# A change to a kernel

A Trainium2 kernel in raw Bass. Each change is traced through the code before it is run; then its result is given, and at the end why.

## The inputs

From the reference program:

~~~python
kernel_name = 'mk_gnn_preln_d4_gnn_r16_e114c2'
~~~

The reference program's inputs, by name, type and shape:

~~~text
x: float32 [6250, 128]
src: int32 [100000]
dst: int32 [100000]
edge_attr_128: float32 [100000, 128]
edge_attr_3: float32 [100000, 3]
edge_weight: float32 [100000]
L0_gnn_W_self: float32 [128, 128]
L0_gnn_W_neigh: float32 [128, 128]
L0_gnn_bias: float32 [128]
L1_gnn_W1: float32 [128, 128]
L1_gnn_b1: float32 [128]
L1_gnn_W2: float32 [128, 128]
L1_gnn_b2: float32 [128]
L1_gnn_W3: float32 [128, 128]
L1_gnn_b3: float32 [128]
L2_gnn_W_agg: float32 [3, 128, 128]
L2_gnn_W_root: float32 [3, 128, 128]
L2_gnn_b: float32 [3, 128]
L3_gnn_W1: float32 [128, 128]
L3_gnn_as1: float32 [128]
L3_gnn_ad1: float32 [128]
L3_gnn_We1: float32 [3, 128]
L3_gnn_ae1: float32 [128]
L3_gnn_b1: float32 [128]
L3_gnn_g1: float32 [128]
L3_gnn_be1: float32 [128]
L3_gnn_W2: float32 [128, 128]
L3_gnn_as2: float32 [128]
L3_gnn_ad2: float32 [128]
L3_gnn_We2: float32 [3, 128]
L3_gnn_ae2: float32 [128]
L3_gnn_b2: float32 [128]
L3_gnn_g2: float32 [128]
L3_gnn_be2: float32 [128]
L3_gnn_W3: float32 [128, 128]
L3_gnn_as3: float32 [128]
L3_gnn_ad3: float32 [128]
L3_gnn_We3: float32 [3, 128]
L3_gnn_ae3: float32 [128]
L3_gnn_b3: float32 [128]
L3_gnn_g3: float32 [128]
L3_gnn_be3: float32 [128]
~~~

## The kernel

This version passes the check below. Parts that the changes do not touch are left out, as marked.

~~~python
from contextlib import ExitStack
import numpy as np
import concourse.bass as bass
from concourse import mybir
ALU = mybir.AluOpType
ACT = mybir.ActivationFunctionType
F32 = mybir.dt.float32
I32 = mybir.dt.int32
BF16 = mybir.dt.bfloat16
I16 = mybir.dt.int16
U16 = mybir.dt.uint16
AX = mybir.AxisListType
P = 128
N, E, D = 6250, 100000, 128
NT = -(-N // P)
# ... lines 16 to 22 left out
ET = 784
# ... lines 24 to 26 left out
ITERS = ET // BT
# ... lines 28 to 30 left out
TB = 112
NB = ET // TB
ACCW = 6400
SROWS = E - (P - 1) * ET
BIGPOS = float(1 << 20)
# ... lines 36 to 59 left out
PW = 512
PIECES = EPAD // PW
DIST_SLOTS = 3
SAGE = (0, 2, 3, 4)
# ... lines 64 to 66 left out
WN = 8
MASKW = NT * WN
WINDOWS = ET
STEPS = ET + WINDOWS - 1
SLABW = 64
SLABS = WINDOWS * WN // SLABW
SLAB_WORDS = NT * SLABW
LOAD_REGS = 8
# ... lines 75 to 81 stand in the diff
UNITS = NT // UNIT_TILES
# ... lines 83 to 88 stand in the diff
        def sb(name, shape, dt=F32):
            return ctx.enter_context(nc.sbuf_tensor(name, shape, dt))
        def sem(name):
            return ctx.enter_context(nc.semaphore(name))
        def sems(name, n):
            return [sem(f"{name}{i}") for i in range(n)]
        def dram(name, shape, dt=F32):
            return nc.dram_tensor(name, shape, dt, kind="Internal").ap()
# ... lines 97 to 106 left out
        dst_tiles = dram("dst_tiles", (P, ET), I32)
        adjacency = dram("adjacency", (P, SLABS * SLAB_WORDS))
        X = sb("X", [P, NT * D])
        H = sb("H", [P, ACCW])
        GT = sb("GT", [P, 2 * NT * D])
        G, T = GT[:, 0:NT * D], GT[:, NT * D:2 * NT * D]
# ... lines 113 to 115 left out
        iota_coli = sb("iota_coli", [P, 1], I32)
        src_t = sb("src_t", [P, ET], I32)
# ... lines 118 to 120 left out
        shared = sb("shared", [P, 2 * ET + 2 * PW])
# ... lines 122 to 124 left out
        seg0_row = sb("seg0_row", [1, ET], I32)
        vecs = sb("vecs", [P, 20 * D])
        mats = sb("mats", [P, 14 * D])
        iota_row = sb("iota_row", [P, D])
        iota_col = sb("iota_col", [P, 1])
        iota_int = sb("iota_int", [P, D], I32)
        ident = sb("ident", [P, P])
        before = sb("before", [P, P])
        ones = sb("ones", [P, P])
        ones_bf = sb("ones_bf", [3, P], BF16)
# ... lines 135 to 143 left out
        rank0_row = sb("rank0_row", [1, NT], I32)
        firstpos = sb("firstpos", [P, NT], I32)
        lastpos = sb("lastpos", [P, NT], I32)
        rcount = sb("rcount", [P, NT])
        small = sb("small", [P, 8 * NT])
# ... lines 149 to 156 left out
        PS = ctx.enter_context(nc.psum_tensor("PS", [P, 8 * 512], F32))
        iota_ps = PS[:, 8 * 512 - D:8 * 512]
        def bank(b, w=512):
# ... lines 160 to 192 left out
        def stat_at(c):
            at = 2560 + c % 2 * 512
# ... lines 195 to 197 left out
        def turned_at(k, c):
            if k == 2:
                at = 1536 + c % 2 * 512
            else:
                at = 2048 if k in SAGE else 2560 + c % 2 * 512
            return PS[:, at:at + width(c)]
        def product_at(k, c):
            if k == 2:
                at = 2560 + c % 2 * 512
            else:
                at = 2560 if k in SAGE else c % 2 * 512
# ... lines 209 to 211 left out
        def wide_products(c):
            at = c % 2 * 1024
# ... lines 214 to 286 left out
        first = wide(T, 1)
        prod = wide(T, 2)
        scan_rows = onehot.rearrange("p a b -> p (a b)")
        filt = wide(H, 2)
        def real(i):
            return not isinstance(i, int) or 0 <= i < ITERS
        def wait(eng, semaphore, count):
            if not isinstance(count, int) or count > 0:
                eng.wait_ge(semaphore, count)
# ... lines 296 to 302 left out
        dst_i, src_i, ew = scan_tmp(G, 0).bitcast(I32), scan_tmp(G, 5).bitcast(I32), scan_tmp(G, 4)
        dst_f, dst_t, first_s = scan_tmp(G, 1), scan_tmp(G, 2), scan_tmp(G, 3)
        w0, w1, w2, cut_s, lo_s = scan_tmp(G, 6), scan_tmp(G, 7), scan_tmp(G, 4), scan_tmp(G, 1), scan_tmp(G, 0)
        bf = G[:, 5 * ET:8 * ET].bitcast(BF16).rearrange("p (q e) -> p q e", q=6)
        lo_bf = G[:, 4 * ET:4 * ET + ET // 2].bitcast(BF16)
        dst_ti = scan_tmp(G, 3).bitcast(I32)
        def by_tile(i):
            return T[0:TB, i * NB * P:(i + 1) * NB * P]
        dst_bi, src_bi = by_tile(0).bitcast(I32), by_tile(1).bitcast(I32)
# ... lines 312 to 316 left out
        wprod = H[:, 0:9 * D]
        def blocks_of(ap):
            return ap.rearrange("p (b c) -> p b c", c=P)
        def two_banks(base):
            return PS[:, base:base + 4 * TB], PS[:, base + 512:base + 512 + 3 * TB]
        def block_at(base, b):
            o = base + b // 4 * 512 + b % 4 * TB
            return slice(o, o + TB)
# ... lines 325 to 328 left out
        Gs = [scan_tmp(G, i) for i in range(8)]
        Hs = [scan_tmp(H, i) for i in range(4)]
        turned = H[0:TB, 4 * ET:4 * ET + NB * P]
        back = H[:, ACCW - 2 * GROUP_WORDS:ACCW]
        at_f = G[:, ET:3 * ET].rearrange("p (j c) -> p j c", c=2)
        at_l = H[:, 0:2 * ET].rearrange("p (j c) -> p j c", c=2)
        hot_bf = onehot.rearrange("p a b -> p (a b)")[:, 0:BE // 2].bitcast(BF16)\
            .rearrange("p (h a b) -> p h a b", h=2, b=D)
        scalars3 = G[:, 0:2 * NT].rearrange("p (t c) -> p t c", c=2)
        nd3 = nd[:].rearrange("p (t c) -> p t c", c=2)
        attr_att = acc[:, 0:3 * ET]
        attr3 = attr_att.rearrange("p (j c) -> p j c", c=3)
        als_n, ald_n, self_n, amax_n, exs_n, rden_n = (small[:, i * NT:(i + 1) * NT] for i in range(6))
        mean_var = small[:, 6 * NT:8 * NT].rearrange("p (t c) -> p t c", c=2)
        rstd_n, shift_n = norm[:, 0:NT], norm[:, NT:2 * NT]
        key_t, slo_t = shared[:, 0:ET], shared[:, ET:2 * ET]
        int_a, int_b = shared[:, 2 * ET:2 * ET + PW].bitcast(I32), shared[:, 2 * ET + PW:2 * ET + 2 * PW].bitcast(I32)
# ... lines 346 to 367 stand in the diff
            j = i % (RING // 2)
            if i % RING < RING // 2:
                at = 2 * ET + j * MASKW // 2
                return shared[:, at:at + MASKW // 2].bitcast(BF16)
            return cut_rows[:, j * MASKW:(j + 1) * MASKW]
        def slab(q):
            return H[:, q % 2 * SLAB_WORDS:(q % 2 + 1) * SLAB_WORDS]
        def steps_by(c):
            return max(0, -(-STEPS * (c - STEP_FROM + 1) // (NG - STEP_FROM)))
        def nslabs(c):
            return min(SLABS, (c + 1) * CW // SLABW) - c * CW // SLABW
        def slot_of(n):
            r = n % SLOTS
            of = RO.rearrange("p a b -> p (a b)") if r == SLOTS - 1 else GT[:, r * UNIT_WORDS:(r + 1) * UNIT_WORDS]
            return of[:, 0:UNIT_WORDS].rearrange("p (s h d) -> p s h d", h=UNIT_TILES, d=SLABW)
# ... lines 383 to 499 left out
        edges_counted = sem("edges_counted")
        tiles_compared = sem("tiles_compared")
        tables_ready = sem("tables_ready")
        masked = sem("masked")
        stepped = sem("stepped")
        evacuated = sem("evacuated")
        slabs_moved = sem("slabs_moved")
# ... lines 507 to 542 left out
            def step(ins, s=own):
                count[s] = count.get(s, 0) + 1
                ins.then_inc(s, 1)
                eng.wait_ge(s, count[s])
# ... lines 547 to 550 left out
        def _(sp):
            sp.wait_ge(pads_set, 1)
            def load(signal, to, of):
                sp.dma_start(to, of).then_inc(signal, 16)
            def edges_by_tile(q, to, name):
                head, to = (NB - 1) * TB * P, blocks_of(to)
# ... lines 557 to 605 left out
            def late_inputs():
# ... lines 607 to 610 left out
                for l in range(3):
                    load(loads, we_bc[:, l * 3 * D:(l + 1) * 3 * D],
                         a[f"L3_gnn_We{l + 1}"].rearrange("(o c) f -> o (c f)", o=1).broadcast_to([P, 3 * D]))
                    load(loads, ae_bc[:, l * D:(l + 1) * D], a[f"L3_gnn_ae{l + 1}"].unsqueeze(0).broadcast_to([P, D]))
# ... lines 615 to 620 left out
            def distances(p):
                wait(sp, z_ready[0], p - DIST_SLOTS + 1)
                n = min(PW, E - p * PW)
                sp.dma_start(dist_slot(p)[:, 0:n], a["edge_weight"][p * PW:p * PW + n].unsqueeze(0).broadcast_to([P, n]))\
                    .then_inc(dist_in[p % DIST_SLOTS], 16)
            def store_softs(p):
                sp.wait_ge(soft_made, p + 1)
                sp.dma_start(soft_rows[:, p * PW:(p + 1) * PW], soft_slot(p)).then_inc(soft_stored[p % 2], 16)
# ... lines 629 to 640 left out
            def first_softs(i, h):
                wait(sp, z_ready[1], i * 2 + h - 1)
                hold(sp)
                sp.dma_start(half(soft, h), soft_rows[:, ds(i * BE + h * HE, HE)]).then_inc(soft_in[h], 16)
            def attributes(i, h):
                wait(sp, msg_ready, i * 2 + h - 1)
                e = i * BE + h * HE
                tiles = HT if not isinstance(i, int) else min(HT, (E - e) // P)
                sp.dma_start(half(attr, h)[:, 0:tiles * D].rearrange("p (t f) -> p t f", f=D),
                             a["edge_attr_128"][ds(e, tiles * P), :].rearrange("(t p) f -> p t f", p=P))\
# ... lines 651 to 655 left out
            def store_products(i, h):
                if real(i):
                    sp.wait_ge(scan_copied, i * 2 + h + 1)
                    sp.dma_start(prod_rows[ds(i * BE + h * HE, HE), :].rearrange("(t p) f -> p t f", p=P),
                                 half(scan_rows, h).rearrange("p (t f) -> p t f", f=D)).then_inc(prod_stored[h], 16)
            def product_transfers(i):
                for h in range(2):
                    attributes(i, h)
                    if real(i + 1):
                        first_softs(i + 1, h)
                    store_products(i - 2 + h, 1 - h)
                    wait(sp, keep_bc, i * 2 + h - 1)
                    hold(sp)
                    sp.dma_start(half(cut_row, h), flat_bf[0:6, ds(i * BE + h * HE, HE)]).then_inc(cut_in_row[h], 16)
            def store_chunk(k, c, rows3):
                rows_of = slice(tiles_of(c)[0] * P, (tiles_of(c)[-1] + 1) * P)
# ... lines 672 to 681 stand in the diff
            def load_units(k):
                for c in range(NCH):
                    for u in range(UNITS):
                        n = ((k - 3) * NCH + c) * UNITS + u
                        if n == 0:
                            sp.wait_ge(nodes_ready, turn[2] * NCH + UNITS)
                        elif n == 1:
                            sp.wait_ge(nodes_ready, (turn[2] + 1) * NCH)
                            sp.wait_ge(h_chunks, 3 * NCH + 2)
                        elif n == 2:
                            sp.wait_ge(h_chunks, 3 * NCH + 9)
                        elif n >= SLOTS:
                            sp.wait_ge(units_used, n - SLOTS + 1)
                        of = adjacency[:, c * CH * 2 * SLAB_WORDS:(c * CH * 2 + nslabs(c)) * SLAB_WORDS]\
                            .rearrange("p (s h d) -> p s h d", h=NT, d=SLABW)
                        sp.dma_start(slot_of(n)[:, 0:nslabs(c)],
                                     of[:, :, u * UNIT_TILES:(u + 1) * UNIT_TILES, :]).then_inc(units_in[n % SLOTS], 16)
            for k in range(K):
# ... lines 700 to 702 left out
                if k == 2:
                    sp.dma_start(key_t.bitcast(I32), dst_tiles).then_inc(slabs_moved, 16)
# ... lines 705 to 709 left out
                if k in GAT:
# ... lines 711 to 713 left out
                    with sp.Fori(0, ITERS) as i:
                        for h in range(2):
                            sp.wait_ge(lo_bc[h], i + l * ITERS)
                            sp.dma_start(lo_row[:, h * 1024:(h + 1) * 1024], flat_bf[6:7, ds(i * BE + h * 1024, 1024)])\
# ... lines 718 to 729 left out
                    sp.dma_start(al_flat.rearrange("(b t c) -> t b c", t=TB, c=P),
# ... lines 731 to 734 left out
                    sp.dma_start(G[:, ET:3 * ET], at_first.rearrange("(p j) c -> p (j c)", p=P)).then_inc(first_ld, 16)
# ... lines 736 to 738 left out
                    sp.dma_start(turned.rearrange("p (b c) -> p b c", c=P),
                                 ex_flat.rearrange("(b t c) -> t b c", t=TB, c=P)).then_inc(ex_loaded, 16)
                    sp.wait_ge(last_in, l + 1)
                    sp.dma_start(at_last.rearrange("(p j) c -> p (j c)", p=P), H[:, 0:2 * ET]).then_inc(last_st, 16)
# ... lines 743 to 745 left out
                    sp.dma_start(G, perm_rows).then_inc(perm_loaded, 16)
                    for g in range(SG // 2, SG):
                        take_back(g)
                if k == 0:
# ... lines 750 to 757 left out
                    sp.dma_start(perm_rows, G).then_inc(perm_stored, 16)
                if k == 2:
                    store_slabs()
                    sp.dma_start(G, perm_rows).then_inc(perm_loaded, 16)
# ... lines 762 to 784 left out
        def _(pool):
# ... lines 786 to 794 left out
            def at(idx):
                return bass.IndirectOffsetOnAxis(idx, 0)
            for k in GATHERED:
                pool.wait_ge(table_stored, 16 * table_parts[k])
                def gathers(i, h):
                    if k == 1:
                        wait(pool, msg_ready, i * 2 + h - 1)
                    else:
                        wait(pool, multiplied[h], i + turn[k] * ITERS)
# ... lines 804 to 851 left out
        def _(s):
# ... lines 853 to 857 left out
            def copy_turned(k, c):
                s.wait_ge(p_turned, c + 1 + k * NCH)
                wait(s, p_product, c + k * NCH - 1)
                nc.scalar.activation(mid_at(c), turned_at(k, c), ACT.Copy).then_inc(p_copied, 1)
            n_inverse = 0
            def deviation(x, to, by_log=False):
# ... lines 864 to 866 left out
                if by_log:
                    step(nc.scalar.activation(to, x, ACT.Ln, bias=col(EPSC)))
                    nc.scalar.activation(to, to, ACT.Exp, scale=-0.5).then_inc(inverse_ready, 1)
                else:
                    nc.scalar.activation(to, x, ACT.Sqrt, bias=col(EPSC)).then_inc(inverse_ready, 1)
# ... lines 872 to 883 left out
            rank0 = [s.alloc_register(f"rank0_{j}") for j in range(CH)]
            def copy_windows(k, c):
                done = turn[k] * NCH
                n = len(tiles_of(c))
                s.load(rank0[0:n], rank0_row[0:1, c * CH:c * CH + n])
                first = [s.snap(r, min_val=0, max_val=ACCW - D) for r in rank0[0:n]]
                wait(s, ranks_ready, done + c - 1)
                for j in range(n):
                    last = nc.scalar.activation(rows[:, c % 2 * HT + j, :], acc[:, ds(first[j], D)], ACT.Copy)
                last.then_inc(windows_copied, 1)
            def copy_ranks(k):
                done = turn[k] * NCH
# ... lines 896 to 900 left out
                for c in range(NCH):
                    if c + 1 < NCH:
                        copy_windows(k, c + 1)
                    s.wait_ge(ranks_ready, done + c + 1)
                    wait(s, nodes_ready, done + c - 1)
                    nc.scalar.activation(by_rank_stage(c), by_rank(c), ACT.Copy).then_inc(ranks_copied, 1)
                    after_ranks(k, c - 2)
                for c in range(NCH - 2, NCH + 1):
                    after_ranks(k, c)
                if k in GAT:
                    deviation(var_col, scale_col)
            def after_ranks(k, c):
                if k == 0:
                    normalize(k + 1, c)
            def normalize(k, c):
                if 0 <= c < NCH:
# ... lines 917 to 940 stand in the diff
                for c in range(NCH):
                    copy_turned(k, c)
                    s.wait_ge(units_used, (done + c + 1) * UNITS)
                    wait(s, means_ready, done + c - 1)
                    nc.scalar.activation(sums_sb(c), sums_at(c), ACT.Copy).then_inc(sums_copied, 1)
                    if k == 4:
                        normalize(5, c - 1)
                if k == 4:
                    for c in range(NCH - 1, NCH + 1):
                        normalize(5, c)
            def copy_perm(m):
# ... lines 952 to 955 left out
                nc.scalar.activation(G[:, m * PERM_BLOCKS * D:m * PERM_BLOCKS * D + w], perm_ps[:, 0:w], ACT.Copy)\
                    .then_inc(perm_copied, 1)
            def softplus_products():
                copy_turned(1, 0)
                for c in range(NCH):
# ... lines 961 to 963 left out
                    step(nc.scalar.activation(flat(G, c), flat(G, c), ACT.Exp))
                    nc.scalar.activation(flat(G, c), flat(G, c), ACT.Ln, bias=1.0).then_inc(ln_out, 1)
# ... lines 966 to 968 left out
            def product_slot(i, h):
                scan_copy(*((i, 0) if h else (i - 1, 1)))
                if real(i + 1):
                    m = (i + 1) * 2 + h
                    s.wait_ge(z_ready[1], m + 1)
                    wait(s, soft_ready, m - 1)
                    hold(s)
                    to = half(lnp, h)
                    nc.scalar.activation(to, banks(h), ACT.Relu, bias=bias_cols[:, 3:4], scale=-1.0).then_inc(clamped, 1)
                    s.wait_ge(clamped, m + 1)
                    nc.scalar.activation(to, to, ACT.Exp, bias=col(THIRTY), scale=-1.0).then_inc(exp_done, 1)
                    s.wait_ge(exp_done, m + 1)
                    nc.scalar.activation(to, to, ACT.Ln, bias=1.0).then_inc(ln_done[1], 1)
# ... lines 982 to 985 left out
            def first_logs(p):
                s.wait_ge(z_ready[0], p + 1)
                wait(s, soft_made, p - 1)
                to = log_slot(p)
                step(nc.scalar.activation(to, filter_bank(p), ACT.Relu, bias=bias_cols[:, 2:3], scale=-1.0))
                step(nc.scalar.activation(to, to, ACT.Exp, bias=col(THIRTY), scale=-1.0))
                nc.scalar.activation(to, to, ACT.Ln, bias=1.0).then_inc(ln_done[0], 1)
# ... lines 993 to 1020 left out
            def scan_copy(i, h):
                if real(i):
                    s.wait_ge(scan_turned, i * 2 + h + 1)
                    wait(s, prod_stored[h], i * 16)
                    hold(s)
                    nc.scalar.activation(half(scan_rows, h), banks(2 + h), ACT.Copy).then_inc(scan_copied, 1)
# ... lines 1027 to 1066 left out
        def _(pe):
            mm, tr = nc.tensor.matmul, nc.tensor.transpose
# ... lines 1069 to 1090 left out
            def sum_inputs():
# ... lines 1092 to 1094 left out
                mm(PS[:, 2049:2052], ones[:], col(ASUM, 3), start=True, stop=True).then_inc(pre_out, 1)
            def turn_rows(k, c):
# ... lines 1097 to 1101 left out
                wait(pe, p_copied, c + k * NCH - slack(k))
# ... lines 1103 to 1105 left out
            def multiply_rows(k, c):
                pe.wait_ge(p_copied, c + 1 + k * NCH)
                wait(pe, p_done, c + k * NCH - slack(k))
                for j, t in enumerate(tiles_of(c)):
                    row = mid_at(c)[:, j * D:(j + 1) * D]
# ... lines 1111 to 1126 left out
            def to_nodes(k):
                done = turn[k] * NCH
# ... lines 1129 to 1133 left out
                def weigh_ranks(c):
                    pe.wait_ge(windows_copied, done + c + 1)
                    wait(pe, ranks_copied, done + c - 1)
                    for j in range(len(tiles_of(c))):
                        last = mm(by_rank(c)[:, j * D:(j + 1) * D], rows[:, c % 2 * HT + j, :], seg_matrix[k],
                                  start=True, stop=True)
                    last.then_inc(ranks_ready, 1)
                def move_ranks(c):
                    pe.wait_ge(ranks_copied, done + c + 1)
                    wait(pe, nodes_used, done + c - 1)
                    for j in range(len(tiles_of(c))):
                        last = mm(by_node(c)[:, j * D:(j + 1) * D], G3[:, c * CH + j, :],
# ... lines 1146 to 1154 left out
            def turn_outputs(k):
                for c in range(NCH):
                    pe.wait_ge(h_chunks, (k + 1) * NCH + c + 1)
                    wait(pe, stat_taken, (k - 5) * NCH + c - 1)
# ... lines 1159 to 1162 left out
                if k < K - 1:
                    mm(shifted_ps, shift_wide, row_matrix[k + 1], start=True, stop=True)
                    mm(shifted_a_ps, shift_wide, attends(k - 4), start=True, stop=True)\
                        .then_inc(shift_spread, 1)
                else:
                    mm(scale_row_ps, scale_wide, ident[:], start=True, stop=True)
                    mm(shift_row_ps, shift_wide, ident[:], start=True, stop=True).then_inc(shift_spread, 1)
            def count_nodes(q):
                h = q % 2
                pe.wait_ge(count_ready[h], q // 2 + 1)
                for j in range(HT):
                    last = mm(counts_ps, lo_digit[:, h, j, :], hi_digit[:, h, j, :], start=(q == 0 and j == 0),
                              stop=(q == NG - 1 and j == HT - 1))
                last.then_inc(counted[h], 1)
            def sum_facts():
                pe.wait_ge(facts_in, 1)
                for q, (m, x) in enumerate(((before, plocal), (ones, plocal), (before, count), (ones, count))):
                    last = mm(facts_ps[:, q, :], m[:], x[:], start=True, stop=True)
                last.then_inc(facts_out, 1)
            def turn_perms(m):
                pe.wait_ge(perm_made, m + 1)
                wait(pe, perm_copied, m)
# ... lines 1185 to 1188 left out
                if s >= 3:
                    c, b = divmod(s - 3, 2)
                    pe.wait_ge(added[c % 2], c // 2 * HT + (b + 1) * 4 + turn[k] * (ITERS * HT))
            def count_tiles(p):
                pe.wait_ge(tiles_compared, p + 1)
                for b in range(NB):
                    last = mm(counted_ps[:, 0:plan_width(p)], ones_tiles, compared(b)[:, 0:plan_width(p)],
                              start=(b == 0), stop=(b == NB - 1))
# ... lines 1197 to 1217 stand in the diff
                   skip_group_check=True).then_inc(stepped, 1)
            def first_filter(p):
                pe.wait_ge(rbf_ready, p + 1)
                wait(pe, soft_made, p - 1)
                mm(filter_bank(p), mat(M["W1"]), dist_slot(p), start=True, stop=True).then_inc(z_ready[0], 1)
            def edge_pass(k):
                for c in range(NG):
                    h, i = c % 2, c // 2
                    pe.wait_ge(*gathered_by(k, c))
                    pe.wait_ge(onehot_ready[h], i + 1 + turn[k] * ITERS)
                    for j in range(real_tiles(c)):
# ... lines 1229 to 1234 left out
                        last = mm(window_at(k, c, j), rows[:, r, :], onehot[:, r, :], start=True, stop=True)
# ... lines 1236 to 1241 left out
                    elif 1 <= c <= NCH:
# ... lines 1243 to 1245 left out
                    if k == 0:
                        if COUNT_FROM < c <= FACTS_AT:
                            for q in range(2):
                                count_nodes(2 * (c - 1 - COUNT_FROM) + q)
                        if c == FACTS_AT + 2:
                            sum_facts()
                        if PERM_FROM < c <= PERM_FROM + PERMS:
                            turn_perms(c - 1 - PERM_FROM)
                        if c == LATE + 1:
                            sum_inputs()
# ... lines 1256 to 1262 stand in the diff
                        for i in range(steps_by(c - 1), steps_by(c)):
                            adjacency_step(i)
            def dense_pass(k):
                done = (k - 3) * NCH
                of = dense_in_rows(k)
                def add_units(c, units):
                    for u in units:
                        n = (done + c) * UNITS + u
                        pe.wait_ge(units_in[n % SLOTS], 16 * (n // SLOTS + 3))
                        for j in range(UNIT_TILES):
# ... lines 1273 to 1275 left out
                            last = mm(sums_at(c).rearrange("p (s d) -> p s d", d=SLABW), of[:, t, :],
                                      slot_of(n)[:, 0:nslabs(c), j, :], start=(t == 0), stop=(t == NT - 1))
                        last.then_inc(units_used, 1)
                def means(c):
                    pe.wait_ge(sums_copied, done + c + 1)
                    wait(pe, means_used, done + c)
                    for j in range(len(tiles_of(c))):
                        last = mm(means_at(c)[:, j * D:(j + 1) * D], sums_sb(c)[:, j * D:(j + 1) * D], seg_matrix[k],
                                  start=True, stop=True)
                    last.then_inc(means_ready, 1)
                for c in range(NCH):
                    wait(pe, sums_copied, done + c - 1)
# ... lines 1288 to 1295 left out
            def weighted_pass(k):
                for c in range(NG):
# ... lines 1298 to 1307 left out
                    for j in range(real_tiles(c)):
# ... lines 1309 to 1312 left out
                        last = mm(PS[:, o:o + D], block[:, j * D:(j + 1) * D], onehot[:, h * HT + j, :],
                                  start=True, stop=True)
                    last.then_inc(multiplied[h], 1)
            def second_filter(i, h):
                if real(i):
                    pe.wait_ge(soft_in[h], (i + 1) * 16)
                    wait(pe, start_ready, i * 2 + h - 1)
# ... lines 1320 to 1322 left out
            def turn_messages(i, h):
                if real(i):
                    pe.wait_ge(msg_ready, i * 2 + h + 1)
                    wait(pe, scan_copied, i * 2 + h - 1)
# ... lines 1327 to 1329 left out
            def spread_cutoffs(i, h, pick, after, to, done):
                if real(i):
# ... lines 1332 to 1335 left out
                    last.then_inc(done, 1)
# ... lines 1337 to 1419 left out
        def _(v):
            tt, ts, stt = nc.vector.tensor_tensor, nc.vector.tensor_scalar, nc.vector.scalar_tensor_tensor
# ... lines 1422 to 1462 left out
            def first_ranks():
# ... lines 1464 to 1467 left out
                for base, op in ((2048, ALU.not_equal), (3072, ALU.add)):
                    for (lo, hi), x in zip(parts, two_banks(base)):
                        n = min(hi, ET - 1) - lo
                        to = row_a[:, lo + 1:lo + 1 + n]
# ... lines 1472 to 1486 left out
            def cutoff_turns():
# ... lines 1488 to 1490 left out
                stt(w0, ew, 0.1, w0, ALU.mult, ALU.subtract).then_inc(cut_in, 1)
# ... lines 1492 to 1612 left out
            def take_product(k, c):
# ... lines 1614 to 1620 left out
                else:
                    to, of = chunk(T3, c), as_tiles(product_at(k, c))
                    tt(to, of, vec_nodes(bias_vec[k], len(tiles_of(c))), ALU.add).then_inc(p_done, 1)
            def zero_acc(k):
                step(memset(acc[:], 1.0 if k == 1 else 0.0))
            def make_onehot(k, c):
                h, t = c % 2, c * HT
                iota = iota_row[:] if k == 2 else iota_ps
                tt(onehot[:, h * HT:(h + 1) * HT, :], iota.unsqueeze(1).broadcast_to([P, HT, D]),
                   loc_t[:, t:t + HT].unsqueeze(2).broadcast_to([P, HT, D]), ALU.is_equal).then_inc(onehot_ready[h], 1)
            seg_regs = [v.alloc_register(f"segment{j}") for j in range(HT)]
            def add_group(k, c, t, between=None):
# ... lines 1633 to 1635 left out
                first = [v.snap(r, min_val=0, max_val=ACCW - D) for r in seg_regs]
# ... lines 1637 to 1641 left out
                for j in range(n):
                    if c == NG - 1 and j == LH:
                        v.wait_ge(*multiplied_by(k, c))
                    if j == 0:
                        wait(v, added[1 - h], (i + h) * HT + before_pass)
                    else:
                        v.wait_ge(added[h], i * HT + j + before_pass)
                    at = acc[:, ds(first[j], D)]
                    tt(at, at, window_at(k, c, j), ALU.add).then_inc(added[h], 1 if j < n - 1 else HT - n + 1)
# ... lines 1651 to 1681 left out
            def edge_keys():
                dst8, digit, own, first = (scan_tmp(G, i) for i in range(4))
                v.wait_ge(slabs_moved, 16)
                step(ts(dst8.bitcast(I32), key_t.bitcast(I32), 3, None, ALU.arith_shift_right))
                step(ts(digit.bitcast(I32), key_t.bitcast(I32), WN - 1, None, ALU.bitwise_and))
                step(copy(own, digit.bitcast(I32)))
                step(copy(first, dst8.bitcast(I32)))
                step(stt(own, srchi_t[:], float(WN), own, ALU.mult, ALU.add))
                step(stt(key_t, first, 512.0, own, ALU.mult, ALU.add))
                step(ts(digit.bitcast(I32), src_t[:], P - 1, None, ALU.bitwise_and))
                step(copy(slo_t, digit.bitcast(I32)))
            def step_constants():
                for q in range(PW // D):
                    step(ts(iota_16[:, q * D:(q + 1) * D], iota_int[:], q * D, None, ALU.add))
                step(memset(zeros_bf, 0.0))
                step(memset(ones_tiles, 1.0))
                step(copy(tile_ints, last_dst))
                step(ts(tile_ints, tile_ints, 3, None, ALU.arith_shift_right))
                step(copy(tile_window, tile_ints))
                step(ts(only_last, iota_col[0:TB, :], float(TB - 1), BIGPOS, ALU.is_equal, ALU.mult))
# ... lines 1702 to 1708 stand in the diff
                    if p < PLANS:
# ... lines 1710 to 1717 stand in the diff
                part = slice(p * PW, p * PW + n)
                v.wait_ge(edges_counted, p + 1)
# ... lines 1720 to 1745 stand in the diff
                if c == 1:
                    step_constants()
# ... lines 1748 to 1757 stand in the diff
                if i % LOAD_REGS == 0:
                    v.load(tile_regs, tile_row[:, i:i + LOAD_REGS])
                    tile_at[:] = [v.snap(r, min_val=0, max_val=ET - 1) for r in tile_regs]
                t = tile_at[i % LOAD_REGS]
                wait(v, stepped, i - RING + 1)
                ts(lo_slot(i), iota_16[:, 0:D], slo_t[:, ds(t, 1)], None, ALU.is_equal)
                ts(mask_slot(i), iota_16[:, 0:MASKW], window_cols[:, i:i + 1], key_t[:, ds(t, 1)], ALU.add, ALU.is_equal)\
                    .then_inc(masked, 1)
            def gather_and_build():
                made = 0
                def masks_to(n):
                    nonlocal made
                    while made < min(n, STEPS):
# ... lines 1771 to 1774 left out
                for c in range(NG):
                    begun, ended = steps_by(c - 1), steps_by(c)
                    if c >= STEP_FROM:
# ... lines 1778 to 1788 left out
            def dense_layer(k):
                done = (k - 3) * NCH
                for c in range(NCH):
                    g, x = chunk(acc3 if k == 3 else H3, c), chunk(X3, c)
                    v.wait_ge(means_ready, done + c + 1)
# ... lines 1794 to 1807 left out
            def first_softplus(p):
                v.wait_ge(ln_done[0], p + 1)
                wait(v, soft_stored[p % 2], 16 * (p // 2))
                stt(soft_slot(p), filter_bank(p), bias_cols[:, 0:1], log_slot(p), ALU.add, ALU.max).then_inc(soft_made, 1)
            def node_digits(q):
                h, t = q % 2, q * HT
                wait(v, counted[h], q // 2)
                step(tt(lo_digit[:, h, :, :], iota_ps.unsqueeze(1).broadcast_to([P, HT, D]),
                        lo_t[:, t:t + HT].unsqueeze(2).broadcast_to([P, HT, D]), ALU.is_equal))
                tt(hi_digit[:, h, :, :], iota_ps[:, 0:NT].unsqueeze(1).broadcast_to([P, HT, NT]),
                   hi_t[:, t:t + HT].unsqueeze(2).broadcast_to([P, HT, NT]), ALU.is_equal).then_inc(count_ready[h], 1)
# ... lines 1819 to 1842 left out
            def make_perms(m):
                wait(v, perm_turned, m)
# ... lines 1845 to 1849 left out
            def weighted_pass(k):
# ... lines 1851 to 1858 left out
                for c in range(NG):
                    if c + 2 < NG:
                        done = {}
# ... lines 1862 to 1865 left out
                        done[real_tiles(c + 2) - 1].then_inc(onehot_ready[c % 2], 1)
# ... lines 1867 to 1870 left out
            def messages(i, h):
                if real(i):
# ... lines 1873 to 1878 left out
                    wait(v, msg_turned, i * 2 + h - 1)
# ... lines 1880 to 1882 left out
            def softplus(i, h):
                if real(i):
                    v.wait_ge(ln_done[1], i * 2 + h + 1)
                    wait(v, msgf_ready, i * 2 + h - 1)
# ... lines 1887 to 1889 left out
            def feature_messages(i, h):
                v.wait_ge(msg_turned, i * 2 + h + 1)
                v.wait_ge(soft_ready, i * 2 + h + 1)
                wait(v, keep_ready, i * 2 + h - 1)
                hold(v)
                stt(half(msgf, h), half(filt, h), -LN2, banks(2 + h), ALU.add, ALU.mult).then_inc(msgf_ready, 1)
            def first_factors(i, h):
                v.wait_ge(start_bc, i * 2 + h + 1)
                v.wait_ge(msgf_ready, i * 2 + h + 1)
                wait(v, scanned, i * 2 + h - 1)
                hold(v)
                tt(half(first, h), half(msgf, h), banks(h), ALU.mult).then_inc(start_ready, 1)
# ... lines 1902 to 1904 left out
            def running_products(i, h):
                v.wait_ge(keep_ready, i * 2 + h + 1)
                wait(v, scanned, i * 2 + h)
                wait(v, scan_turned, i * 2 + h - 1)
# ... lines 1909 to 1934 left out
            def mean_layer(k):
                v.wait_ge(p_done, (k + 1) * NCH)
                if k == 2:
                    v.wait_ge(slabs_moved, 16 * (SLABS + 1))
# ... lines 1939 to 1986 left out
            def attention(k):
# ... lines 1988 to 2012 left out
                def pick(i, h):
                    at = l * ITERS + i
                    mask = Hs[h][:, 0:HT * NT].rearrange("p (t c) -> p t c", c=NT)
                    cand = PS[:, (4 + h) * 512:(4 + h) * 512 + HT * NT].rearrange("p (t c) -> p t c", c=NT)
                    v.wait_ge(al_done[h], at)
                    v.wait_ge(al_rows[h], at + 1)
# ... lines 2019 to 2077 left out
            def attention_layer(k):
                l = k - 5
                for c in range(NCH):
# ... lines 2081 to 2084 left out
                    stt(g, g, 0.01, g, ALU.mult, ALU.max).then_inc(h_chunks, 1)
# ... lines 2086 to 2172 left out
~~~

## The check

Each version is built for the chip and then run in the instruction-level simulator with its race detector on. The run must end, and the outputs must be finite and agree with the reference within bounds. A version can fail by a data race, a semaphore race, a deadlock, NaN or inf, wrong values, a read of memory that it has not written, or a refusal by the build. The simulator fills memory that was never written with NaN and refuses most reads of bytes that still belong to an earlier tile.

## Change 1, to the kernel above

~~~diff
--- before.py
+++ after.py
@@ -75,7 +75,7 @@
 BANKS = 4
 FIRST_BANK = 3
 PLAN_FROM = 2
-STEP_FROM = 8
+STEP_FROM = 9
 LEAD = 6
 RING = 8
 UNIT_TILES = 7
@@ -83,6 +83,8 @@
 UNIT_WORDS = CW * UNIT_TILES
 SLOTS = 4
 PLANS = -(-(STEPS + 1) // PW)
+ALL_PLANS = PLANS + -(-WINDOWS // PW)
+AHEAD = 4
 def build(nc, a, out):
     ds = bass.ds
     with ExitStack() as ctx:
@@ -346,22 +348,20 @@
         iota_16 = work[:, 0:PW // 2].bitcast(I16)
         zeros_bf = work[0:3, PW // 2:PW // 2 + MASKW // 2].bitcast(BF16)
         last_dst = nd[0:TB, 0:NB]
-        sp_table = small[0:1, 0:NT].bitcast(U16)
         tile_ints = small[0:TB, 64:64 + NB].bitcast(I32)
         tile_window, tile_end = small[0:TB, 72:72 + NB], small[0:TB, 80:80 + NB]
         only_last = small[0:TB, 88:89]
         ones_tiles = small[0:TB, 128:128 + P // 2].bitcast(BF16)
         window_cols = G[:, 0:STEPS + 1]
-        bank_row, column_row, tile_row = (G[0:1, (1 + i) * (STEPS + 1):(2 + i) * (STEPS + 1)].bitcast(I32)
-                                          for i in range(3))
-        freed_row = small[0:1, 4 * NT:6 * NT].bitcast(U16)
+        window_row, tile_row = (G[0:1, (1 + i) * (STEPS + 1):(2 + i) * (STEPS + 1)].bitcast(U16) for i in range(2))
+        done_row = G[0:1, 3 * (STEPS + 1):3 * (STEPS + 1) + WINDOWS].bitcast(U16)
         def compared(b):
             if b < 4:
                 return cut_rows[0:TB, b * PW:(b + 1) * PW]
             return bn[0:TB, (b - 4) * PW // 2:(b - 3) * PW // 2].bitcast(BF16)
         counted_ps = PS[:, 7 * 512:8 * 512]
         def plan_width(p):
-            return min(PW, STEPS + 1 - p * PW) if p < PLANS else SLABS
+            return min(PW, STEPS + 1 - p * PW) if p < PLANS else min(PW, WINDOWS - (p - PLANS) * PW)
         def lo_slot(i):
             return bn[:, i % RING * D // 2:(i % RING + 1) * D // 2].bitcast(BF16)
         def mask_slot(i):
@@ -672,10 +672,8 @@
                 sp.dma_start(table[k % 2][rows_of, :].rearrange("(t p) f -> p t f", p=P), chunk(rows3, c))\
                     .then_inc(table_stored, 16)
             def store_slabs():
-                sp.wait_ge(tables_ready, 1)
                 for q in range(SLABS):
-                    done = sp.value_load(sp_table[:, q:q + 1], min_val=9, max_val=STEPS + 1)
-                    sp.wait_ge(evacuated, done)
+                    sp.wait_ge(evacuated, AHEAD + WN * (q + 1))
                     sp.wait_ge(slabs_moved, 16 * (q + 1))
                     sp.dma_start(adjacency[:, q * SLAB_WORDS:(q + 1) * SLAB_WORDS], slab(q)).then_inc(slabs_moved, 16)
                 sp.wait_ge(slabs_moved, 16 * (SLABS + 1))
@@ -917,24 +915,22 @@
                     inverse_deviation(k, c)
                 if 1 <= c <= NCH:
                     normalized_rows(k, c - 1)
-            column_regs = [s.alloc_register(f"column{j}") for j in range(LOAD_REGS)]
+            done_regs = [s.alloc_register(f"done{j}") for j in range(LOAD_REGS)]
             def evacuations():
                 s.wait_ge(tables_ready, 1)
                 s.wait_ge(table_stored, 16 * table_parts[2])
-                s.wait_ge(edges_counted, PLANS + 2)
-                for i in range(STEPS + 1):
-                    if i % LOAD_REGS == 0:
-                        s.load(column_regs, column_row[:, i:i + LOAD_REGS])
-                        to = [s.snap(r, min_val=0, max_val=SLAB_WORDS + SLABW - WN) for r in column_regs]
-                        freed = s.value_load(freed_row[:, i // WN:i // WN + 1], min_val=16, max_val=16 * SLABS)
-                        s.wait_ge(slabs_moved, freed)
-                    column = to[i % LOAD_REGS]
-                    bank_of = s.snap((column // WN) % BANKS * 512 + FIRST_BANK * 512, min_val=FIRST_BANK * 512,
-                                     max_val=(FIRST_BANK + BANKS - 1) * 512)
-                    wait(s, stepped, i)
-                    wait(s, evacuated, i)
-                    nc.scalar.activation(H[:, ds(column, SLAB_WORDS)].rearrange("p (h d) -> p h d", d=SLABW)[:, :, 0:WN],
-                                         PS[:, ds(bank_of, MASKW)].rearrange("p (h d) -> p h d", d=WN), ACT.Copy)\
+                s.nop(nofuse=True).then_inc(evacuated, AHEAD)
+                for w in range(WINDOWS):
+                    if w % LOAD_REGS == 0:
+                        s.load(done_regs, done_row[:, w:w + LOAD_REGS])
+                        steps_done = [s.snap(r, min_val=1, max_val=STEPS) for r in done_regs]
+                    if w % WN == 0 and w // WN >= 2:
+                        s.wait_ge(slabs_moved, 16 * (w // WN))
+                    s.wait_ge(stepped, steps_done[w % LOAD_REGS])
+                    at = w % (2 * WN) // WN * SLAB_WORDS + w % WN * WN
+                    to = H[:, at:at + SLAB_WORDS].rearrange("p (h d) -> p h d", d=SLABW)[:, :, 0:WN]
+                    bank_of = (FIRST_BANK + w % BANKS) * 512
+                    nc.scalar.activation(to, PS[:, bank_of:bank_of + MASKW].rearrange("p (h d) -> p h d", d=WN), ACT.Copy)\
                         .then_inc(evacuated, 1)
             def dense_layer(k):
                 done = (k - 3) * NCH
@@ -1197,21 +1193,19 @@
                 last.then_inc(edges_counted, 1)
             def open_banks():
                 pe.wait_ge(tables_ready, 1)
-                mm(PS[:, 6 * 512:6 * 512 + MASKW], ones_bf[:], zeros_bf, start=True, stop=True)
-                mm(PS[:, 3 * 512 + MASKW:3 * 512 + MASKW + 4], ones_bf[:], zeros_bf[:, 0:4], start=True, stop=True)\
-                    .then_inc(edges_counted, 1)
-            bank_regs = [pe.alloc_register(f"bank{j}") for j in range(LOAD_REGS)]
-            bank_at = []
+                mm(PS[:, 3 * 512 + MASKW:3 * 512 + MASKW + 4], ones_bf[:], zeros_bf[:, 0:4], start=True, stop=True)
+            window_regs = [pe.alloc_register(f"window{j}") for j in range(LOAD_REGS)]
+            window_of = []
             def adjacency_step(i):
                 if i % LOAD_REGS == 0:
-                    pe.load(bank_regs, bank_row[:, i:i + LOAD_REGS])
-                    bank_at[:] = [pe.snap(r, min_val=0, max_val=BANKS - 1) for r in bank_regs]
-                bank_now = bank_at[i % LOAD_REGS]
-                to = pe.snap(bank_now * 512 + FIRST_BANK * 512, min_val=FIRST_BANK * 512,
+                    pe.load(window_regs, window_row[:, i:i + LOAD_REGS])
+                    window_of[:] = [pe.snap(r, min_val=0, max_val=WINDOWS - 1) for r in window_regs]
+                now = window_of[i % LOAD_REGS]
+                to = pe.snap(now % BANKS * 512 + FIRST_BANK * 512, min_val=FIRST_BANK * 512,
                              max_val=(FIRST_BANK + BANKS - 1) * 512)
-                opened = pe.snap((bank_now + 1) % BANKS * 512 + FIRST_BANK * 512 + MASKW,
+                opened = pe.snap((now + 1) % BANKS * 512 + FIRST_BANK * 512 + MASKW,
                                  min_val=FIRST_BANK * 512 + MASKW, max_val=(FIRST_BANK + BANKS - 1) * 512 + MASKW)
-                wait(pe, evacuated, i - 1)
+                pe.wait_ge(evacuated, pe.snap(now + AHEAD - 2, min_val=AHEAD - 2, max_val=WINDOWS + AHEAD))
                 pe.wait_ge(masked, i + 1)
                 mm(PS[:, ds(opened, 4)], ones_bf[:], zeros_bf[:, 0:4], start=True, stop=True)
                 mm(PS[:, ds(to, MASKW)], lo_slot(i), mask_slot(i), start=False, stop=True,
@@ -1256,7 +1250,7 @@
                         for p in pieces_of(c):
                             first_filter(p)
                     if k == 2:
-                        if 0 <= c - PLAN_FROM <= PLANS:
+                        if 0 <= c - PLAN_FROM < ALL_PLANS:
                             count_tiles(c - PLAN_FROM)
                         if c == STEP_FROM:
                             open_banks()
@@ -1702,7 +1696,6 @@
                 step(tt(tile_window[:, NB - 1:NB], tile_window[:, NB - 1:NB], only_last, ALU.add))
                 step(stt(tile_end, iota_row[0:TB, 0:NB], float(TB), tile_window, ALU.mult, ALU.add))
                 step(ts(tile_end, tile_end, iota_col[0:TB, :], None, ALU.add))
-                step(ts(tile_window, tile_window, -9.0, None, ALU.add))
             def compare_tiles(p):
                 w = plan_width(p)
                 for b in range(NB):
@@ -1710,8 +1703,8 @@
                         last = ts(compared(b)[:, 0:w], iota_16[0:TB, 0:w], float(p * PW), tile_end[:, b:b + 1],
                                   ALU.add, ALU.is_gt)
                     else:
-                        last = ts(compared(b)[:, 0:w], iota_16[0:TB, 0:w], 8.0, tile_window[:, b:b + 1],
-                                  ALU.mult, ALU.is_gt)
+                        last = ts(compared(b)[:, 0:w], iota_16[0:TB, 0:w], float((p - PLANS) * PW + 1),
+                                  tile_window[:, b:b + 1], ALU.add, ALU.is_gt)
                 step(last, tiles_compared)
             def plan_steps(p):
                 n = plan_width(p)
@@ -1720,26 +1713,15 @@
                 w = window_cols[:, part]
                 step(stt(w, iota_16[:, 0:n], float(p * PW), counted_ps[:, 0:n], ALU.add, ALU.subtract))
                 step(copy(tile_row[:, part], counted_ps[0:1, 0:n]))
-                row, a, b = w[0:1, :], int_a[0:1, 0:n], int_b[0:1, 0:n]
-                step(copy(a, row))
-                step(ts(bank_row[:, part], a, BANKS - 1, None, ALU.bitwise_and))
-                step(ts(a, row, 15.0, None, ALU.add))
-                step(ts(b, a, 15, None, ALU.bitwise_and))
-                step(ts(a, b, 3, None, ALU.arith_shift_right))
-                step(ts(a, a, float(SLAB_WORDS - SLABW), None, ALU.mult))
-                step(stt(column_row[:, part], b, float(WN), a, ALU.mult, ALU.add))
-                step(ts(a, row, 7.0, None, ALU.add))
-                step(ts(b, a, 3, None, ALU.arith_shift_right))
-                step(ts(a, b, -1.0, 1.0, ALU.add, ALU.max))
-                step(ts(freed_row[:, p * PW // WN:(p * PW + n) // WN].unsqueeze(2),
-                        a.rearrange("o (g w) -> o g w", w=WN)[:, :, WN - 1:WN], 16.0, None, ALU.mult))
+                step(copy(window_row[:, part], w[0:1, :]))
                 step(ts(w, w, 512.0, None, ALU.mult))
-            def plan_stores():
-                v.wait_ge(edges_counted, PLANS + 1)
-                row = int_a[0:1, 0:SLABS].bitcast(F32)
-                step(stt(row, iota_16[0:1, 0:SLABS], 8.0, counted_ps[0:1, 0:SLABS], ALU.mult, ALU.add))
-                step(copy(iota_ps, iota_row[:]))
-                step(ts(sp_table, row, 9.0, None, ALU.add), tables_ready)
+            def plan_evacuations(p):
+                n, first = plan_width(p), (p - PLANS) * PW
+                v.wait_ge(edges_counted, p + 1)
+                step(stt(done_row[:, first:first + n], iota_16[0:1, 0:n], float(first + 1), counted_ps[0:1, 0:n],
+                         ALU.add, ALU.add))
+            def plans_done():
+                step(copy(iota_ps, iota_row[:]), tables_ready)
             def plan(c):
                 if c == 0:
                     edge_keys()
@@ -1748,10 +1730,12 @@
                 p = c - PLAN_FROM
                 if 0 < p <= PLANS:
                     plan_steps(p - 1)
-                if 0 <= p <= PLANS:
+                elif PLANS < p <= ALL_PLANS:
+                    plan_evacuations(p - 1)
+                if 0 <= p < ALL_PLANS:
                     compare_tiles(p)
-                if p == PLANS + 1:
-                    plan_stores()
+                if p == ALL_PLANS:
+                    plans_done()
             tile_regs = [v.alloc_register(f"tile{j}") for j in range(LOAD_REGS)]
             tile_at = []
             def mask_step(i):
~~~

### Trace

1. The hunks, in order.
- Constants: STEP_FROM 8→9; ALL_PLANS and AHEAD are new.
- Tables in G and `small`: `sp_table`, `bank_row`, `column_row` and `freed_row` go. `window_row`, `tile_row` and `done_row` are U16 in G row 0. `plan_width` changes.
- SP `store_slabs`: fixed waits on `evacuated`; the `tables_ready` wait goes.
- ACT `evacuations`: one evacuation per window instead of per step, with static addresses. A nop adds AHEAD to `evacuated`.
- PE `open_banks`: the bank 6 write and one `edges_counted` increment go. `adjacency_step` waits `evacuated` through a register.
- PE `edge_pass`: count trips run to ALL_PLANS.
- Vector: the -9 shift goes, the second compare changes, `plan_evacuations` and `plans_done` replace `plan_stores`.

2. Numbers. ET=WINDOWS=784, STEPS=1567, STEPS+1=1568. PLANS=ceil(1568/512)=4 and ALL_PLANS=4+ceil(784/512)=6. NT=49, MASKW=392, SLAB_WORDS=3136, SLABS=98. The widths for p=0..5 are 512, 512, 512, 32, 512, 272. Each fits the 512 columns of bank 7 and of `compared(b)`.

3. Do the plan trips agree between Vector and PE? Vector has p=c-2. Trips c=3..6 run `plan_steps(0..3)`. c=7 (p=5) runs `plan_evacuations(4)`, then `compare_tiles(5)`. c=8 (p=6) runs `plan_evacuations(5)` and `plans_done`. PE runs `count_tiles(0..5)` at c=2..7 and `open_banks` at c=9. `edges_counted` gets one increment per count and the last wait asks for 6. The numbers meet.

4. Is `counted_ps` overwritten while Vector reads it? `count_tiles(5)` waits `tiles_compared` 6, which Vector gives after `plan_evacuations(4)` ended in a waited `step`. The other way, `compare_tiles(5)` rewrites `compared` after `v.wait_ge(edges_counted, p + 1)` with value 5, so PE has finished count 4. Copying `iota_row` to `iota_ps` (bank 7) follows the wait for 6. No overlap of PE and Vector in bank 7 remains. `make_onehot` reads `iota_row` for k == 2, so the clobbered `iota_ps` has no printed reader meanwhile.

5. Is `done_row` the right number? Step s has tile t(s) = tiles with s > tile_end, and window s - t. With tile_end[t] = t + last window of t, tile t+1 resumes in the window where t ended. The last step of window w is w + t, where t counts tiles whose last window is at most w. The compare is `iota_16 + ((p - PLANS) * PW + 1) > tile_window`, that is w+1 > last window, which counts exactly those. `done_row` then holds w+1+t. At w=783 the last tile carries BIGPOS, so t=783 and the value is 1567=STEPS, within the bound. At w=0 the minimum is 1. Every window has at least one step, so each evacuated bank has been written.

6. Do the rows fit, and who writes them? `window_row` starts at word 1568, `tile_row` at 3136, `done_row` at 4704 and ends at 5488 of 6272. U16 slices reach 1568 elements of 3136 and 784 of 1568. Groups of 8 divide both 1568 and 784, so no load reads an unwritten element. `window_row` is copied before `step(ts(w, w, 512.0, ...))`. `edge_keys` used G only at c=0, with waits. Values up to 1567 are exact in U16. Starts are 2-byte aligned, as the Trainium skill asks under operand start alignment in its SBUF page.

7. What about a load of eight U16 elements into eight registers? The old code loaded single U16 values and groups of eight I32. The Trainium skill does not say whether a group load takes U16. This stays a small build risk.

8. Bounds of snaps: at i=1560 PE loads elements 1560..1567. Element 1567 is 1567-783=784, while the snap says `max_val=WINDOWS - 1`=783. Step 1567 never runs, so the value never addresses anything. It hurts only if a snap checks its bound at run time; nothing printed shows that. It remains open.

9. PE against ACT over banks. A step in window `now` writes bank 3+now%4 and opens bank 3+(now+1)%4, last held by window now-3. The wait is `evacuated >= now + 2`. ACT gives 4 plus one per window, so now+2 means now-2 windows done, that is 0..now-3. For now=0 the wait is 2, met by the nop. For now=3 it is 5: window 0 evacuated, and bank 3 reopens. For now=783 it is 785: windows to 780 done. ACT reads bank w only after `stepped >= done`, and PE next touches it in window w+3. No collision.

10. `has_written` bits: `open_banks` clears bank 3 for window 0. Each step clears the next bank before any accumulation there, and never the current one. The first `start=False` write overwrites and later ones add, which is the rule in the Trainium skill's PSUM page. The removed bank 6 write served the old evacuation before window 0, so its loss is harmless.

11. Is the nop's increment a false completion signal? It fires without earlier ACT work completing, but PE knows ACT's earlier PSUM reads complete through `p_copied`, and `tables_ready`, which PE waits for in `open_banks`, lies behind Vector's reads of the products. The first activation waits on `stepped`, which PE gives only after the nop, so the two kinds of increment are ordered.

12. Slabs. At w=16, ACT waits `slabs_moved` 32: the key load gives 16 and the slab 0 store 16. At w=776 it waits 16*97, and slab 95 is stored. SP waits 4+8(q+1), for q=97 788, and ACT totals 4+784=788. ACT is a strict FIFO, so that count covers all eight windows. The SP store is serialised, so counts are whole. Addresses: w%16=15 gives at=3192, end 6328 of 6400; w%16=8 gives 3136. Dropping ACT's wait on its own semaphore leaves neighbours that write disjoint 8-word strips.

13. Removed waits. SP's `tables_ready` is no longer needed, as SP reads no table. ACT's `edges_counted` wait is covered by `stepped`, since PE increments it after `open_banks`. G is reloaded with `perm_rows` after all slabs, hence after all register loads. Is there a cycle? PE in window w needs window w-3, whose steps are past; ACT needs slab g-2, whose windows are evacuated. None. `steps_by(8)`=0 and `steps_by(NG-1)`=1567, so all steps run. The lines of `gather_and_build` that place the masks are left out, but they use STEP_FROM.

14. Weighing. No fault follows from printed lines. The riskiest new access is PE opening bank (now+1)%4 while ACT might still read it; `pe.wait_ge(evacuated, pe.snap(now + AHEAD - 2, ...))` closes it. What remains is the bound 783 against a loaded 784, and the group load of U16. The forecast is that the version passes.

Verdict before the run: it passes the check (chance of passing: 80 in 100).

### Result

The version passed the check.

## Why change 1 passed

A near version was refused by the build:

~~~text
loaded_wait: it waits on a semaphore against a value that is loaded from memory and that nothing bounds; a chip waits for ever on a negative one: load it with value_load(min_val=, max_val=), which asserts them, or wait against max(value, 0): ['Activation_Activation_done0_snap_21251', 'Activation_Activation_done0_snap_21284', 'Activation_Activation_done0_snap_21317', 'Activation_Activation_done0_snap_21351', 'Activation_Activation_done0_sn
~~~

From that version to this one:

~~~diff
--- before.py
+++ after.py
@@ -354,6 +354,6 @@
         ones_tiles = small[0:TB, 128:128 + P // 2].bitcast(BF16)
         window_cols = G[:, 0:STEPS + 1]
-        window_row, tile_row = (G[0:1, (1 + i) * (STEPS + 1):(2 + i) * (STEPS + 1)].bitcast(I32) for i in range(2))
-        done_row = G[0:1, 3 * (STEPS + 1):3 * (STEPS + 1) + WINDOWS].bitcast(I32)
+        window_row, tile_row = (G[0:1, (1 + i) * (STEPS + 1):(2 + i) * (STEPS + 1)].bitcast(U16) for i in range(2))
+        done_row = G[0:1, 3 * (STEPS + 1):3 * (STEPS + 1) + WINDOWS].bitcast(U16)
         def compared(b):
             if b < 4:
~~~

A wait against a value loaded from memory could have broken the build. ACT executes `s.wait_ge(stepped, steps_done[w % LOAD_REGS])` with registers filled from `done_row`. The near version differs only in viewing `window_row`, `tile_row` and `done_row` as I32 instead of U16. It was refused with `loaded_wait`, which names the `Activation_Activation_done0_snap_...` values. The rule comes from the message: a loaded value that nothing bounds may be negative, and a chip then waits for ever. The `snap(r, min_val=1, max_val=STEPS)` was there too and did not satisfy the check. A U16 element cannot be negative, so `.bitcast(U16)` supplies the lower bound. The type is the only thing that differs between the refused version and the one that passed, so it is what the checker accepted. PE's wait on `now + AHEAD - 2` has the same shape, but the printed part of the message does not name it.

The values fit: `done_row` runs up to 783 + 1 + 783 = 1567.

The bank protocol holds separately. In window `now`, PE opens bank 3 + (now+1)%4, last used by window now-3. Its wait for now+2 means windows 0 to now-3 are evacuated, since the nop gives 4. ACT reads a window only after its last step.

The trace in hindsight. The forecast was right. Steps 9 and 10 decided it: a bank is reopened only after its old window has been evacuated, and never while it accumulates. Step 7 asked whether a group of eight U16 elements may be loaded; the build's acceptance settles that. Step 8's loaded 784 against `max_val=WINDOWS - 1` did not stop the run. Step 5 found by arithmetic that the smallest loaded wait value is 1, but the trace never asked what shows the build that the value cannot be negative, which is the near version's refusal; step 6 used the U16 type only for size, exactness and alignment. Step 11 rested on left-out lines for what `p_copied` and `tables_ready` cover, and step 13 left mask placement in `gather_and_build` open.

To carry over. When a semaphore wait starts to take its count from a register loaded from memory, check what keeps that value from being negative: here the unsigned type of the loaded row did, and the bounds given to `snap` did not satisfy the build.
